# Input stage: zeroing of the stacked-query buffer spread over the Vector and Scalar engines, and one mask constant removed

A Trainium2 kernel in raw Bass, reviewed for correctness before it was run.

## The reference

~~~python
import numpy as np
import jax
import jax.numpy as jnp
def _softmax(x, axis=-1):
    return jax.nn.softmax(x, axis=axis)
def _gelu(x):
    return jax.nn.gelu(x, approximate=True)
def _silu(x):
    return jax.nn.silu(x)
def _sigmoid(x):
    return jax.nn.sigmoid(x)
def _layernorm(x, axis=-1, eps=1e-05):
    m = jnp.mean(x, axis=axis, keepdims=True)
    v = jnp.var(x, axis=axis, keepdims=True)
    return (x - m) / jnp.sqrt(v + eps)
def _scatter_add(tgt, idx, src, axis=0):
    return tgt.at[idx].add(src)
def _segment_sum(src, seg, n):
    return jax.ops.segment_sum(src, seg, n)
kernel_name = 'mk_recurrent_d2_jaxref_r8_5a699d'
def setup_inputs(seed: int=0):
    np.random.seed(seed)
    _w = jnp.asarray
    def _L0_attn_setup():
        import math
        import jax, jax.numpy as jnp
        import numpy as np
        B, T, D = (2, 256, 256)
        NH, NKV = (32, 8)
        HD = D // NH
        key = jax.random.key(seed)
        kx, kq, kk, kv, ko = jax.random.split(key, 5)
        s = 1.0 / math.sqrt(D)
        return {'x': jax.random.normal(kx, (B, T, D), dtype=jnp.float32), 'wq': jax.random.normal(kq, (D, NH * HD), dtype=jnp.float32) * s, 'wk': jax.random.normal(kk, (D, NKV * HD), dtype=jnp.float32) * s, 'wv': jax.random.normal(kv, (D, NKV * HD), dtype=jnp.float32) * s, 'wo': jax.random.normal(ko, (NH * HD, D), dtype=jnp.float32) * s}
    _L0_attn_in = _L0_attn_setup()
    def _L0_ffn_setup():
        import jax, jax.numpy as jnp
        import numpy as np
        NUM_EXPERTS = 32
        TOP_K = 4
        HIDDEN = 256
        INTER = 96
        key = jax.random.key(seed)
        k1, k2, k3, k4 = jax.random.split(key, 4)
        hidden_states = jax.random.normal(k1, (4, 64, HIDDEN), dtype=jnp.float32)
        gate = jax.random.normal(k2, (HIDDEN, NUM_EXPERTS), dtype=jnp.float32) * 0.02
        gate_up_proj = jax.random.normal(k3, (NUM_EXPERTS, HIDDEN, 2 * INTER), dtype=jnp.float32) * 0.02
        down_proj = jax.random.normal(k4, (NUM_EXPERTS, INTER, HIDDEN), dtype=jnp.float32) * 0.02
        return {'hidden_states': hidden_states, 'gate': gate, 'gate_up_proj': gate_up_proj, 'down_proj': down_proj}
    _L0_ffn_in = _L0_ffn_setup()
    def _L1_attn_setup():
        import jax, jax.numpy as jnp
        import numpy as np
        NV, NK, DK, DV, KC = (32, 16, 128, 128, 4)
        EPS = 1e-06
        def _silu(x):
            return x * jax.nn.sigmoid(x)
        def _l2norm(x):
            return x * jax.lax.rsqrt(jnp.sum(x * x, axis=-1, keepdims=True) + EPS)
        def _gated_delta_rule(q, k, v, g, beta):
            tm = lambda x: jnp.moveaxis(x, 1, 0)
            B, T, H = (q.shape[0], q.shape[1], q.shape[2])
            S0 = jnp.zeros((B, H, q.shape[-1], v.shape[-1]), q.dtype)
            def step(S, xs):
                qt, kt, vt, gt, bt = xs
                S = S * jnp.exp(gt)[..., None, None]
                kS = jnp.einsum('bhk,bhkv->bhv', kt, S)
                S = S + bt[..., None, None] * kt[..., :, None] * (vt - kS)[..., None, :]
                o = jnp.einsum('bhk,bhkv->bhv', qt, S)
                return (S, o)
            _, o = jax.lax.scan(step, S0, (tm(q), tm(k), tm(v), tm(g), tm(beta)))
            return jnp.moveaxis(o, 0, 1)
        key = jax.random.key(seed)
        ks = jax.random.split(key, 10)
        B, T, D = (2, 512, 256)
        key_dim, value_dim = (NK * DK, NV * DV)
        conv_dim = 2 * key_dim + value_dim
        s = 0.02
        return {'hidden_states': jax.random.normal(ks[0], (B, T, D), jnp.float32), 'W_qkv': jax.random.normal(ks[1], (D, conv_dim), jnp.float32) * s, 'W_z': jax.random.normal(ks[2], (D, value_dim), jnp.float32) * s, 'W_b': jax.random.normal(ks[3], (D, NV), jnp.float32) * s, 'W_a': jax.random.normal(ks[4], (D, NV), jnp.float32) * s, 'conv_w': jax.random.normal(ks[5], (conv_dim, KC), jnp.float32) * 0.2, 'dt_bias': jnp.ones((NV,), jnp.float32), 'A_log': jnp.log(jax.random.uniform(ks[6], (NV,), jnp.float32, 0.5, 16.0)), 'norm_w': jnp.ones((DV,), jnp.float32), 'W_out': jax.random.normal(ks[7], (value_dim, D), jnp.float32) * s}
    _L1_attn_in = _L1_attn_setup()
    def _L1_ffn_setup():
        import jax, jax.numpy as jnp
        import numpy as np
        H = 256
        I = 176
        E = 8
        K = 2
        B, S = (2, 256)
        key = jax.random.key(seed)
        k0, k1, k2, k3, k4 = jax.random.split(key, 5)
        scale = 1.0 / np.sqrt(H)
        x = jax.random.normal(k0, (B, S, H), dtype=jnp.float32)
        Wr = jax.random.normal(k1, (H, E), dtype=jnp.float32) * scale
        Wg = jax.random.normal(k2, (E, H, I), dtype=jnp.float32) * scale
        Wu = jax.random.normal(k3, (E, H, I), dtype=jnp.float32) * scale
        Wd = jax.random.normal(k4, (E, I, H), dtype=jnp.float32) * (1.0 / np.sqrt(I))
        return {'x': x, 'Wr': Wr, 'Wg': Wg, 'Wu': Wu, 'Wd': Wd}
    _L1_ffn_in = _L1_ffn_setup()
    _d = {'L0_attn_x': _L0_attn_in['x'], 'L0_attn_wq': _L0_attn_in['wq'], 'L0_attn_wk': _L0_attn_in['wk'], 'L0_attn_wv': _L0_attn_in['wv'], 'L0_attn_wo': _L0_attn_in['wo'], 'L0_ffn_gate': _L0_ffn_in['gate'], 'L0_ffn_gate_up_proj': _L0_ffn_in['gate_up_proj'], 'L0_ffn_down_proj': _L0_ffn_in['down_proj'], 'L1_attn_W_qkv': _L1_attn_in['W_qkv'], 'L1_attn_W_z': _L1_attn_in['W_z'], 'L1_attn_W_b': _L1_attn_in['W_b'], 'L1_attn_W_a': _L1_attn_in['W_a'], 'L1_attn_conv_w': _L1_attn_in['conv_w'], 'L1_attn_dt_bias': _L1_attn_in['dt_bias'], 'L1_attn_A_log': _L1_attn_in['A_log'], 'L1_attn_norm_w': _L1_attn_in['norm_w'], 'L1_attn_W_out': _L1_attn_in['W_out'], 'L1_ffn_Wr': _L1_ffn_in['Wr'], 'L1_ffn_Wg': _L1_ffn_in['Wg'], 'L1_ffn_Wu': _L1_ffn_in['Wu'], 'L1_ffn_Wd': _L1_ffn_in['Wd']}
    _x0 = _d['L0_attn_x']
    _d['L0_attn_x'] = jax.random.normal(jax.random.fold_in(jax.random.key(seed), 1), (1, 1024, 256), dtype=_x0.dtype)
    del _x0
    return _d
def reference(L0_attn_x, L0_attn_wq, L0_attn_wk, L0_attn_wv, L0_attn_wo, L0_ffn_gate, L0_ffn_gate_up_proj, L0_ffn_down_proj, L1_attn_W_qkv, L1_attn_W_z, L1_attn_W_b, L1_attn_W_a, L1_attn_conv_w, L1_attn_dt_bias, L1_attn_A_log, L1_attn_norm_w, L1_attn_W_out, L1_ffn_Wr, L1_ffn_Wg, L1_ffn_Wu, L1_ffn_Wd):
    def _L0_attn_ref(x, wq, wk, wv, wo):
        import math
        import jax, jax.numpy as jnp
        import numpy as np
        B, T, D = (2, 256, 256)
        NH, NKV = (32, 8)
        HD = D // NH
        bsz, seqlen, _ = x.shape
        q = (x @ wq).reshape(bsz, seqlen, NH, HD).transpose(0, 2, 1, 3)
        k = (x @ wk).reshape(bsz, seqlen, NKV, HD).transpose(0, 2, 1, 3)
        v = (x @ wv).reshape(bsz, seqlen, NKV, HD).transpose(0, 2, 1, 3)
        rep = NH // NKV
        k = jnp.repeat(k, rep, axis=1)
        v = jnp.repeat(v, rep, axis=1)
        att = jnp.einsum('bhqd,bhkd->bhqk', q.astype(jnp.float32), k.astype(jnp.float32)) / math.sqrt(HD)
        mask = jnp.triu(jnp.ones((seqlen, seqlen), dtype=bool), k=1)
        att = jnp.where(mask[None, None, :, :], -jnp.inf, att)
        att = jax.nn.softmax(att, axis=-1)
        y = jnp.einsum('bhqk,bhkd->bhqd', att, v.astype(jnp.float32)).astype(q.dtype)
        y = y.transpose(0, 2, 1, 3).reshape(bsz, seqlen, NH * HD)
        return y @ wo
    def _L0_ffn_ref(hidden_states, gate, gate_up_proj, down_proj):
        import jax, jax.numpy as jnp
        import numpy as np
        NUM_EXPERTS = 32
        TOP_K = 4
        HIDDEN = 256
        INTER = 96
        batch_size = hidden_states.shape[0]
        x = hidden_states.reshape(-1, HIDDEN)
        num_tokens = x.shape[0]
        router_logits = jnp.einsum('TD,DE->TE', x, gate)
        routing_weights = jax.nn.softmax(router_logits.astype(jnp.float32), axis=-1)
        top_k_weights, top_k_indices = jax.lax.top_k(routing_weights, TOP_K)
        top_k_weights = top_k_weights / top_k_weights.sum(axis=-1, keepdims=True)
        top_k_weights = top_k_weights.astype(x.dtype)
        router_weights = jnp.zeros((num_tokens, NUM_EXPERTS), dtype=x.dtype)
        token_indices = jnp.broadcast_to(jnp.arange(num_tokens)[:, None], top_k_indices.shape)
        router_weights = router_weights.at[token_indices, top_k_indices].set(top_k_weights)
        gate_up = jnp.einsum('TD,EDF->TEF', x, gate_up_proj)
        g, u = jnp.split(gate_up, 2, axis=-1)
        gated = u * jax.nn.silu(g)
        next_states = jnp.einsum('TEF,EFD->TED', gated, down_proj)
        next_states = (next_states * router_weights[..., None]).sum(axis=1)
        return next_states.reshape(batch_size, -1, HIDDEN)
    def _L1_attn_ref(hidden_states, W_qkv, W_z, W_b, W_a, conv_w, dt_bias, A_log, norm_w, W_out):
        import jax, jax.numpy as jnp
        import numpy as np
        NV, NK, DK, DV, KC = (32, 16, 128, 128, 4)
        EPS = 1e-06
        def _silu(x):
            return x * jax.nn.sigmoid(x)
        def _l2norm(x):
            return x * jax.lax.rsqrt(jnp.sum(x * x, axis=-1, keepdims=True) + EPS)
        def _gated_delta_rule(q, k, v, g, beta):
            tm = lambda x: jnp.moveaxis(x, 1, 0)
            B, T, H = (q.shape[0], q.shape[1], q.shape[2])
            S0 = jnp.zeros((B, H, q.shape[-1], v.shape[-1]), q.dtype)
            def step(S, xs):
                qt, kt, vt, gt, bt = xs
                S = S * jnp.exp(gt)[..., None, None]
                kS = jnp.einsum('bhk,bhkv->bhv', kt, S)
                S = S + bt[..., None, None] * kt[..., :, None] * (vt - kS)[..., None, :]
                o = jnp.einsum('bhk,bhkv->bhv', qt, S)
                return (S, o)
            _, o = jax.lax.scan(step, S0, (tm(q), tm(k), tm(v), tm(g), tm(beta)))
            return jnp.moveaxis(o, 0, 1)
        B, T, D = hidden_states.shape
        key_dim, value_dim = (NK * DK, NV * DV)
        mixed = hidden_states @ W_qkv
        z = (hidden_states @ W_z).reshape(B, T, NV, DV)
        beta = jax.nn.sigmoid(hidden_states @ W_b)
        a = hidden_states @ W_a
        g = -jnp.exp(A_log) * jax.nn.softplus(a + dt_bias)
        xp = jnp.pad(mixed, ((0, 0), (KC - 1, 0), (0, 0)))
        conv = sum((xp[:, i:i + T, :] * conv_w[:, i] for i in range(KC)))
        mixed = _silu(conv)
        q, k, v = jnp.split(mixed, [key_dim, 2 * key_dim], axis=-1)
        q = q.reshape(B, T, NK, DK)
        k = k.reshape(B, T, NK, DK)
        v = v.reshape(B, T, NV, DV)
        rep = NV // NK
        q = jnp.repeat(q, rep, axis=2)
        k = jnp.repeat(k, rep, axis=2)
        q = _l2norm(q) * DK ** (-0.5)
        k = _l2norm(k)
        o = _gated_delta_rule(q, k, v, g, beta)
        var = jnp.mean(o * o, axis=-1, keepdims=True)
        o = o * jax.lax.rsqrt(var + 1e-06) * norm_w * _silu(z)
        return o.reshape(B, T, value_dim) @ W_out
    def _L1_ffn_ref(x, Wr, Wg, Wu, Wd):
        import jax, jax.numpy as jnp
        import numpy as np
        H = 256
        I = 176
        E = 8
        K = 2
        B, S = (2, 256)
        router_logits = jnp.einsum('bsh,he->bse', x, Wr)
        probs = jax.nn.softmax(router_logits.astype(jnp.float32), axis=-1)
        topk_w, topk_idx = jax.lax.top_k(probs, K)
        topk_w = topk_w / jnp.sum(topk_w, axis=-1, keepdims=True)
        onehot = jax.nn.one_hot(topk_idx, E, dtype=topk_w.dtype)
        combine = jnp.einsum('bsk,bske->bse', topk_w, onehot)
        g = jnp.einsum('bsh,ehi->besi', x, Wg)
        u = jnp.einsum('bsh,ehi->besi', x, Wu)
        h = jax.nn.silu(g) * u
        y = jnp.einsum('besi,eih->besh', h, Wd)
        out = jnp.einsum('bse,besh->bsh', combine.astype(x.dtype), y)
        return out
    x = L0_attn_x
    xn = _layernorm(x, axis=-1)
    s = _L0_attn_ref(xn, L0_attn_wq, L0_attn_wk, L0_attn_wv, L0_attn_wo)
    g = _silu(_L0_ffn_ref(xn, L0_ffn_gate, L0_ffn_gate_up_proj, L0_ffn_down_proj))
    x = x + s * g
    xn = _layernorm(x, axis=-1)
    s = _L1_attn_ref(xn, L1_attn_W_qkv, L1_attn_W_z, L1_attn_W_b, L1_attn_W_a, L1_attn_conv_w, L1_attn_dt_bias, L1_attn_A_log, L1_attn_norm_w, L1_attn_W_out)
    g = _silu(_L1_ffn_ref(xn, L1_ffn_Wr, L1_ffn_Wg, L1_ffn_Wu, L1_ffn_Wd))
    x = x + s * g
    return x
_drawn_inputs = setup_inputs
def setup_inputs(seed=0):
    import zlib
    import numpy as np
    out = dict(_drawn_inputs(seed))
    spreads = {'L1_attn_dt_bias': (1.0, 0.6), 'L1_attn_norm_w': (1.0, 0.6)}
    factors = {'L0_attn_wq': 8.0,
     'L0_attn_wk': 8.0,
     'L0_attn_wv': 8.0,
     'L0_attn_wo': 8.0,
     'L0_ffn_gate': 8.0,
     'L0_ffn_gate_up_proj': 8.0,
     'L0_ffn_down_proj': 8.0,
     'L1_attn_W_qkv': 4.528,
     'L1_attn_W_z': 4.567,
     'L1_attn_W_b': 8.0,
     'L1_attn_W_a': 8.0,
     'L1_attn_conv_w': 4.551,
     'L1_attn_A_log': 8.0,
     'L1_attn_W_out': 4.544,
     'L1_ffn_Wr': 5.241,
     'L1_ffn_Wg': 4.948,
     'L1_ffn_Wu': 4.63,
     'L1_ffn_Wd': 4.614}
    for name, (base, spread) in spreads.items():
        noise = np.random.default_rng([zlib.crc32(name.encode()), seed]).standard_normal(out[name].shape)
        drawn = base * np.exp(spread * noise) if base else spread * noise
        out[name] = jnp.asarray(drawn.astype(out[name].dtype))
    for name, factor in factors.items():
        out[name] = (out[name] * factor).astype(out[name].dtype)
    return out
~~~

## The kernel before

This version passed the check below.

Parts that the change does not touch are left out, as marked.

~~~python
from contextlib import ExitStack
import numpy as np
import concourse.bass as bass
from concourse import mybir
ALU = mybir.AluOpType
ACT = mybir.ActivationFunctionType
AX = mybir.AxisListType
F32 = mybir.dt.float32
BF16 = mybir.dt.bfloat16
I32 = mybir.dt.int32
P = 128
T, D = 1024, 256
NC = T // P
KT = D // P
HALF = 512
NH, NKV, HD = 32, 8, 8
REP = NH // NKV
E0, TOP0, F0 = 32, 4, 96
G0 = 4
TILES0 = G0 * F0 // P
E1, TOP1, F1 = 8, 2, 176
TILES1 = E1 * F1 // P
ESEL = 32
NV, NK, DK = 32, 16, 128
TAPS = 4
LEVELS = 7
UNITS = 2 * NC
NEG = -1e30
PAIRS = [(0, 0), (0, 1), (1, 0), (1, 1), (0, 2), (2, 0)]
QROWS = HD * len(PAIRS)
SCALE = float(HD) ** -0.5
LN_EPS = 1e-5
# ... lines 33 to 57 left out
def pool_rsqrt_var(nc, pool, step, mv, rstd, minus_half, s_var, s_rstd):
    pool.wait_ge(s_var, 1)
    step.link(nc.gpsimd.tensor_scalar(rstd[:, 0:NC], mv[:, :, 1], LN_EPS, None, ALU.add))
    nc.gpsimd.tensor_tensor(rstd[:, 0:NC], rstd[:, 0:NC], minus_half[:, 0:1].broadcast_to([P, NC]),
                            ALU.pow).then_inc(s_rstd, 1)
def pool_expert_rows(nc, step, sel, width, experts):
# ... lines 64 to 69 left out
def dve_route(dve, step, logits, n_exp, k, rev, w, b, s_logit, s_exp, w3b, w3f):
# ... lines 71 to 73 left out
    def col(ap):
        return ap[:, :].unsqueeze(2).broadcast_to(all_e)
    step.link(dve.tensor_reduce(r1[:, :], logits, AX.X, ALU.max))
    dve.tensor_tensor(lg[:, :, 0:n_exp], logits, col(r1), ALU.subtract).then_inc(s_logit, 1)
# ... lines 78 to 82 left out
    for n in range(k):
        step.link(dve.tensor_reduce(r1[:, :], left[:, :, 0:n_exp], AX.X, ALU.max))
        step.link(dve.tensor_tensor(pick[:, :, 0:n_exp], left[:, :, 0:n_exp], col(r1), ALU.is_equal))
        step.link(dve.tensor_tensor(pick[:, :, 0:n_exp], pick[:, :, 0:n_exp],
                                    rev[:, 0:n_exp].unsqueeze(1).broadcast_to(all_e), ALU.mult))
        step.link(dve.tensor_reduce(ix[:, :], pick[:, :, 0:n_exp], AX.X, ALU.max))
        step.link(dve.tensor_tensor(pick[:, :, 0:n_exp], pick[:, :, 0:n_exp], col(ix), ALU.is_equal))
        step.link(dve.scalar_tensor_tensor(out=left[:, :, 0:n_exp], in0=pick[:, :, 0:n_exp], scalar=-4.0,
                                           in1=left[:, :, 0:n_exp], op0=ALU.mult, op1=ALU.add))
    step.link(dve.tensor_scalar(pick[:, :, 0:n_exp], left[:, :, 0:n_exp], 0.0, None, ALU.is_lt))
    step.link(dve.tensor_tensor(acc[:, :, 0:n_exp], pick[:, :, 0:n_exp], pr[:, :, 0:n_exp], ALU.mult))
    step.link(dve.tensor_reduce(r1[:, :], acc[:, :, 0:n_exp], AX.X, ALU.add))
    step.link(dve.reciprocal(r1[:, :], r1[:, :]))
    step.link(dve.tensor_tensor(acc[:, :, 0:n_exp], acc[:, :, 0:n_exp], col(r1), ALU.mult))
    for part in range(3):
        at = slice(ESEL * part, ESEL * part + n_exp)
        step.link(dve.tensor_copy(w3b[:, :, at], acc[:, :, 0:n_exp]))
        step.link(dve.tensor_copy(w3f[:, :, at], w3b[:, :, at]))
        if part < 2:
            step.link(dve.tensor_tensor(acc[:, :, 0:n_exp], acc[:, :, 0:n_exp], w3f[:, :, at], ALU.subtract))
def build(nc, x, w_attn, w_o, gate0, gu0, down0, w_conv, w_tap, w_z, w_out, w_ba, dt_bias, a_log, norm_w,
          router1, gu1, down1, out):
    with ExitStack() as ctx:
        m = Memory()
        def sb(name, shape, dt=F32):
            return ctx.enter_context(nc.sbuf_tensor(name, shape, dt))
        m.ps = ctx.enter_context(nc.psum_tensor("ps", [P, 8, HALF], F32))
        m.x = sb("x_nat", [P, NC, D])
        m.xn = sb("xn_nat", [P, NC, D])
        m.xnT = sb("xnT", [P, KT, T])
        m.ident = sb("ident", [P, P])
        m.identb = sb("identb", [P, P], BF16)
        m.upto = sb("upto", [P, P])
        m.after = sb("after", [P, P])
        m.ones = sb("ones", [P, P])
        m.future = sb("future", [P, P], BF16)
        m.lmask = sb("lmask", [P, LEVELS, P // 2])
        m.pair_mask = sb("pair_mask", [P, P // 2, 2])
        m.minus_half = sb("minus_half", [P, 1])
        m.plus_half = sb("plus_half", [P, 1])
        m.rev = sb("rev", [P, E0])
        m.yacc = sb("yacc", [P, NC, D])
        m.st = sb("bn_st", [P, NC, 6])
        m.mv = sb("bn_mv", [P, NC, 2])
        m.rstd = sb("rstd", [P, NC])
        with ExitStack() as l0:
            def sb0(name, shape, dt=F32):
                return l0.enter_context(nc.sbuf_tensor(name, shape, dt))
            m.sel0 = sb0("sel0", [P, E0 * F0], BF16)
            m.wT3 = sb0("wT3", [P, T], BF16)
            m.qst = sb0("q_stack", [P, NH, T], BF16)
            m.kst = sb0("k_stack", [P, NKV, T], BF16)
            m.vaug = sb0("v_aug", [P, NKV, NC, 32])
            m.w_o = sb0("w_o", [P, KT, D])
            m.mpart = sb0("m_part", [P, NC, NH, 2])
            stage_inputs(nc, m, x, w_attn, w_o, gate0)
            stage_moe0_and_maxima(nc, m, gu0, down0)
            stage_attention(nc, m)
        m.beta = sb("beta", [P, NV + 2, NC])
        m.g = sb("g", [P, NV + 2, NC])
        m.eg = sb("decays", [P, 3, NV + 2, NC])
        m.neg_egc = sb("neg_egc", [P, NV + 2, NC])
        m.taps = sb("taps", [P, NK + 2, 4, TAPS])
        m.norm_w = sb("norm_w_half", [P, 1])
        with ExitStack() as l1:
            m.sel1 = l1.enter_context(nc.sbuf_tensor("sel1", [P, E1 * F1], BF16))
            m.wT3 = l1.enter_context(nc.sbuf_tensor("l1_wT3", [P, T], BF16))
            stage_l1_inputs(nc, m, router1, w_ba, dt_bias, a_log, norm_w, w_tap)
            stage_moe1(nc, m, gu1, down1)
        stage_delta(nc, m, w_conv, w_z, w_out)
        stage_store(nc, m, out)
def stage_inputs(nc, m, x, w_attn, w_o, gate0):
    with ExitStack() as ctx:
        def sb(name, shape, dt=F32):
            return ctx.enter_context(nc.sbuf_tensor(name, shape, dt))
        def sem(name):
            return ctx.enter_context(nc.semaphore(name))
        ps = m.ps
        NQ, NKC = NH * HD, NKV * HD
        wa = sb("w_attn_sb", [P, KT, NQ + 2 * NKC + E0])
        qp = sb("q_parts", [P, 3, KT, T], BF16)
        kp = sb("k_parts", [NKC, 3, T], BF16)
        rest = sb("rest", [P, 2, T])
        irev = sb("irev", [P, E0], I32)
        route = [sb(f"route{i}", [P, NC, E0]) for i in range(5)]
        route_col = [sb(f"route_col{i}", [P, NC]) for i in range(2)]
        w3b = sb("w3b", [P, NC, 3 * ESEL], BF16)
        w3f = sb("w3f", [P, NC, 3 * ESEL])
        scratch_q = nc.dram_tensor("scratch_q", [3, NQ, T], BF16).ap()
        scratch_k = nc.dram_tensor("scratch_k", [3, NKC, T], BF16).ap()
        in_x, in_w, in_wo = sem("in_x"), sem("in_w"), sem("in_wo")
        s_const, s_ident = sem("const_made"), sem("ident_made")
        s_var, s_rstd, s_xn, s_tr, s_xnT = sem("var"), sem("rstd"), sem("xn_made"), sem("xn_transposed"), sem("xnT_made")
        s_proj = sem("projected")
        s_parts = sem("parts_split")
        s_stored, s_stacked, s_zero = sem("parts_stored"), sem("stacks_loaded"), sem("stacks_zeroed")
        s_dve, s_pool = sem("dve_steps"), sem("pool_steps")
        s_logit, s_exp = sem("logits_shifted"), sem("exp_made")
        s_w3zero = sem("w3_zeroed")
        s_w3, s_wt, s_wT3 = sem("w3_split"), sem("w3_transposed"), sem("wT3_made")
        block = ctx.enter_context(nc.Block())
        @block.sync
        def _(sp):
            sp.dma_start(m.x[:], x.rearrange("b (c p) d -> p (b c) d", p=P)).then_inc(in_x, 16)
            sp.dma_start(wa[:, :, 0:NQ + 2 * NKC], w_attn.rearrange("(k p) n -> p k n", p=P)).then_inc(in_w, 16)
            sp.dma_start(wa[:, :, NQ + 2 * NKC:], gate0.rearrange("(k p) n -> p k n", p=P)).then_inc(in_w, 16)
            sp.dma_start(m.w_o[:], w_o.rearrange("(k p) n -> p k n", p=P)).then_inc(in_wo, 16)
            sp.wait_ge(s_parts, 3)
            sp.dma_start(scratch_k.rearrange("s c t -> c s t"), kp[:]).then_inc(s_stored, 16)
            for k in range(KT):
                for part in range(3):
                    sp.dma_start(scratch_q[part, k * P:(k + 1) * P, :], qp[:, part, k, :]).then_inc(s_stored, 16)
            sp.wait_ge(s_stored, 16 * 7)
            sp.wait_ge(s_zero, 2)
            for r, (a, b) in enumerate(PAIRS):
                rows = slice(HD * r, HD * (r + 1))
                sp.dma_start(m.qst[rows, :, :], scratch_q[a].rearrange("(h d) t -> d h t", d=HD)).then_inc(s_stacked, 16)
                sp.dma_start(m.kst[rows, :, :], scratch_k[b].rearrange("(h d) t -> d h t", d=HD)).then_inc(s_stacked, 16)
            sp.wait_ge(s_stacked, 32 * len(PAIRS))
            sp.wait_ge(in_wo, 16)
        @block.gpsimd
        def _(pool):
            step = Chain(pool, s_pool)
            g = nc.gpsimd
            def select(ap, op, base, pattern, cm, fill):
                step.link(g.affine_select(out=ap, in_=ap, compare_op=op, fill=fill, base=base,
                                          pattern=pattern, channel_multiplier=cm))
            step(g.memset(m.minus_half[:], -0.5))
            step(g.memset(m.plus_half[:], 0.5))
            step.link(g.memset(m.ident[:], 0.0))
            select(m.ident[:], ALU.not_equal, 0, [[-1, P]], 1, 1.0)
            g.tensor_copy(m.identb[:], m.ident[:]).then_inc(s_ident, 1)
            pool_rsqrt_var(nc, pool, step, m.mv, m.rstd, m.minus_half, s_var, s_rstd)
            step(g.memset(m.mpart[:], NEG))
            step(g.iota(irev[:], pattern=[[-1, E0]], base=E0, channel_multiplier=0))
            step(g.memset(m.upto[:], 1.0))
            step(g.memset(m.after[:], 1.0))
            step(g.memset(m.ones[:], 1.0))
            step(g.memset(m.future[:], 0.0))
            step(g.memset(m.lmask[:], 1.0))
            step(g.memset(m.pair_mask[:], 0.0))
            step(g.memset(m.sel0[:], 1.0))
            step.wait()
            step(g.tensor_copy(m.rev[:], irev[:]))
            step.link(g.memset(m.kst[:], 0.0))
            step.link(g.memset(m.kst[32:64, :, :], 1.0))
            select(m.kst[32:64, :, :], ALU.is_ge, QROWS + 2 - 32, [[0, NKV], [0, T]], -1, 0.0)
            pool.sem_inc(s_zero, 1)
            g.memset(w3f[:], 0.0).then_inc(s_w3zero, 1)
            select(m.upto[:], ALU.is_ge, 0, [[1, P]], -1, 0.0)
            select(m.after[:], ALU.is_ge, -1, [[-1, P]], 1, 0.0)
            select(m.future[:], ALU.is_ge, 0, [[1, P]], -1, NEG)
            select(m.pair_mask[:, :, 1], ALU.not_equal, 0, [[-2, P // 2]], 1, -1.0)
            for lv in range(LEVELS):
                s = 1 << lv
                ap = m.lmask[:, lv, :].rearrange("p (b s) -> p b s", s=s)
                select(ap, ALU.is_ge, -s, [[-2 * s, P // (2 * s)], [0, s]], 1, 0.0)
                select(ap, ALU.is_ge, 2 * s - 1, [[2 * s, P // (2 * s)], [0, s]], -1, 0.0)
            pool_expert_rows(nc, step, m.sel0, F0, E0)
        @block.vector
        def _(dve):
            step = Chain(dve, s_dve)
            dve.wait_ge(in_x, 16)
            dve_layer_norm(dve, step, m.x, m.st, m.mv, m.xn, s_var, s_rstd, m.rstd)
            step.wait()
            dve.memset(m.qst[:], 0.0).then_inc(s_zero, 1)
            step.link(dve.memset(m.vaug[:], 0.0))
            step.link(dve.memset(m.vaug[:, :, :, HD:HD + 1], 1.0))
            for n in range(3):
                dve.wait_ge(s_proj, n + 1)
                rows = P if n < 2 else NKC
                banks = slice(4 + 2 * n, 6 + 2 * n) if n < 2 else slice(0, 2)
                src = ps[0:rows, banks, :].rearrange("p b n -> p (b n)")
                parts = [qp[:, s, n, :] if n < 2 else kp[:, s, :] for s in range(3)]
                step.link(dve.tensor_copy(parts[0], src))
                step.link(dve.tensor_tensor(rest[0:rows, 0, :], src, parts[0], ALU.subtract))
                step.link(dve.tensor_copy(parts[1], rest[0:rows, 0, :]))
                dve.tensor_tensor(parts[2], rest[0:rows, 0, :], parts[1], ALU.subtract).then_inc(s_parts, 1)
                dve.wait_ge(s_parts, n + 1)
            dve.wait_ge(s_proj, 4)
            step(dve.tensor_copy(m.vaug[:, :, :, 0:HD].rearrange("p g c d -> p c g d"),
                                 ps[:, 2, :].rearrange("p (c g d) -> p c g d", c=NC, d=HD)))
            dve.wait_ge(s_proj, 5)
            dve.wait_ge(s_w3zero, 1)
            dve_route(dve, step, ps[:, 3, 0:NC * E0].rearrange("p (c e) -> p c e", e=E0), E0, TOP0, m.rev,
                      route, route_col, s_logit, s_exp, w3b, w3f)
            dve.sem_inc(s_w3, 1)
        @block.tensor
        def _(pe):
            pe.wait_ge(s_ident, 1)
            pe.wait_ge(s_dve, 2 * NC)
            for k in range(KT):
                for c in range(NC):
                    mm = pe.transpose(ps[:, 2 * k + c // 4, (c % 4) * P:(c % 4 + 1) * P],
                                      m.xn[:, c, k * P:(k + 1) * P], m.ident[:])
                mm.then_inc(s_tr, 1)
            pe.wait_ge(in_w, 32)
            pe.wait_ge(s_xnT, 2)
            for n in range(2):
                for h in range(2):
                    for k in range(KT):
                        mm = pe.matmul(ps[:, 4 + 2 * n + h, :], wa[:, k, n * P:(n + 1) * P],
                                       m.xnT[:, k, h * HALF:(h + 1) * HALF], start=k == 0, stop=k == KT - 1)
                mm.then_inc(s_proj, 1)
            for h in range(2):
                for k in range(KT):
                    mm = pe.matmul(ps[0:NKC, h, :], wa[:, k, NQ:NQ + NKC],
                                   m.xnT[:, k, h * HALF:(h + 1) * HALF], start=k == 0, stop=k == KT - 1)
            mm.then_inc(s_proj, 1)
            for bank, a, n in ((2, NQ + NKC, NKC), (3, NQ + 2 * NKC, E0)):
                for c in range(NC):
                    for k in range(KT):
                        mm = pe.matmul(ps[:, bank, c * n:(c + 1) * n], m.xnT[:, k, c * P:(c + 1) * P],
                                       wa[:, k, a:a + n], start=k == 0, stop=k == KT - 1)
                mm.then_inc(s_proj, 1)
            pe.wait_ge(s_w3, 1)
            pe.wait_ge(s_parts, 3)
            for c in range(NC):
                mm = pe.transpose(ps[0:3 * ESEL, c // 4, (c % 4) * P:(c % 4 + 1) * P], w3f[:, c, :], m.ident[:])
            mm.then_inc(s_wt, 1)
        @block.scalar
        def _(act):
            for k in range(KT):
                act.wait_ge(s_tr, k + 1)
                nc.scalar.copy(m.xnT[:, k, :], ps[:, 2 * k:2 * k + 2, :].rearrange("p b n -> p (b n)")).then_inc(s_xnT, 1)
            act.wait_ge(s_logit, 1)
            nc.scalar.activation(route[1][:], route[0][:], ACT.Exp).then_inc(s_exp, 1)
            act.wait_ge(s_wt, 1)
            nc.scalar.copy(m.wT3[0:3 * ESEL, :], ps[0:3 * ESEL, 0:2, :].rearrange("p b n -> p (b n)")).then_inc(s_wT3, 1)
            act.wait_ge(s_wT3, 1)
def stage_moe0_and_maxima(nc, m, gu0, down0):
    PASSES = E0 // G0
    FW = G0 * F0
    SBANKS = REP * 12
    NJ = 2 * TILES0
    with ExitStack() as ctx:
        def sb(name, shape, dt=F32):
            return ctx.enter_context(nc.sbuf_tensor(name, shape, dt))
        def sem(name):
            return ctx.enter_context(nc.semaphore(name))
        ps = m.ps
        wgu = sb("w_gate_up", [P, KT, 2, FW])
        wd = sb("w_down", [P, TILES0, D])
        th = sb("tanh_g", [P, 2, HALF])
        hid = sb("hidden", [P, TILES0, T])
        gs = sb("gate_silu", [P, 2, HALF])
        neg_m = sb("neg_m", [P, NC, NH])
        m3f = sb("m3f", [P, NC, 3, NH])
        m3b = sb("m3b", [P, NC, 3, NH], BF16)
        mT3 = sb("mT3", [3 * NH, T], BF16)
        scratch_m = nc.dram_tensor("scratch_m", [3, NH, T], BF16).ap()
        s_wgu, s_wd = sem("w_gate_up_in"), sem("w_down_in")
        s_gu, s_w, s_th = sem("gate_up_made"), sem("weight_row_made"), sem("tanh_made")
        s_gs, s_hu, s_h = sem("gate_silu_made"), sem("hidden_unscaled"), sem("hidden_made")
        s_dn, s_y = sem("down_made"), sem("down_added")
        s_sc, s_max = sem("scores_made"), sem("scores_maxed")
# ... lines 339 to 347 left out
        def _(sp):
# ... lines 349 to 355 left out
            sp.wait_ge(s_mst, 16)
            sp.dma_start(m.qst[QROWS:QROWS + 3, :, :], scratch_m).then_inc(s_mld, 16)
            sp.wait_ge(s_mld, 16)
        @block.tensor
        def _(pe):
            pe.sem_inc(s_gu, 1)
            pe.sem_inc(s_dn, 1)
            with pe.Fori(0, PASSES) as i:
                n_bank = 0
                order = [(hh, b) for hh in range(REP) for b in score_banks(hh)]
                def score_bank():
# ... lines 367 to 370 left out
                    diag = half * HALF + cols == (qt + 1) * P
                    mm = pe.matmul(ps[:, bank, 0:cols], m.qst[:, bass.ds(i * REP + hh, 1), qt * P:(qt + 1) * P],
                                   m.kst[:, bass.ds(i, 1), half * HALF:half * HALF + cols],
                                   start=True, stop=not diag)
# ... lines 375 to 414 left out
            for c in range(NC):
                mm = pe.transpose(ps[0:3 * NH, c // 4, (c % 4) * P:(c % 4 + 1) * P],
                                  m3f[:, c, :, :].rearrange("p s h -> p (s h)"), m.ident[:])
            mm.then_inc(s_mt, 1)
        @block.scalar
        def _(act):
# ... lines 421 to 425 left out
            act.wait_ge(s_mt, 1)
            nc.scalar.copy(mT3[:], ps[0:3 * NH, 0:2, :].rearrange("p b n -> p (b n)")).then_inc(s_mT3, 1)
        @block.vector
        def _(dve):
# ... lines 430 to 494 left out
def stage_attention(nc, m):
    with ExitStack() as ctx:
        def sb(name, shape, dt=F32):
            return ctx.enter_context(nc.sbuf_tensor(name, shape, dt))
        def sem(name):
            return ctx.enter_context(nc.semaphore(name))
# ... lines 501 to 504 left out
        w_yn = m.xn
        inv = sb("inv_sum", [P, NC, NH])
        yT = m.xnT
        tanh_y = m.oT[:, 0:2, :].rearrange("p g (c d) -> p (g c) d", d=D)
# ... lines 509 to 512 left out
        UN = NC * REP
        @block.tensor
        def _(pe):
            pe.sem_inc(s_pv, 2)
            with pe.Fori(0, NKV) as i:
# ... lines 518 to 531 left out
                for kt in range(NC):
                    cols = T - kt * P
                    for h in range(REP):
# ... lines 535 to 538 left out
                        while done < cols:
                            w = min(HALF, cols - done)
                            mm = pe.matmul(ps[:, b0 + done // HALF, 0:w], m.kst[:, bass.ds(i, 1), kt * P:(kt + 1) * P],
                                           m.qst[:, bass.ds(i * REP + h, 1), kt * P + done:kt * P + done + w],
                                           start=True, stop=done > 0)
                            if done == 0:
# ... lines 545 to 572 left out
        def _(act):
# ... lines 574 to 584 left out
            act.wait_ge(s_yt, 1)
            nc.scalar.copy(yT[:].rearrange("p k t -> p (k t)"), ps[:, 4:8, :].rearrange("p b n -> p (b n)")).then_inc(s_yT, 1)
            nc.scalar.activation(tanh_y, m.yacc[:], ACT.Tanh, scale=0.5).then_inc(s_inv, 1)
        @block.vector
        def _(dve):
# ... lines 590 to 597 left out
            for c in range(NC):
# ... lines 599 to 601 left out
                dve.tensor_tensor(w_yn[:, c, :].rearrange("p (h d) -> p h d", d=HD), src[:, :, 0:HD],
                                  inv[:, c, :].unsqueeze(2).broadcast_to([P, NH, HD]), ALU.mult).then_inc(s_yn, 1)
            dve.wait_ge(s_inv, 1)
            step.link(dve.scalar_tensor_tensor(out=m.yacc[:], in0=tanh_y, scalar=1.0, in1=m.yacc[:], op0=ALU.add, op1=ALU.mult))
# ... lines 606 to 609 left out
def stage_store(nc, m, out):
    with ExitStack() as ctx:
        s_out = ctx.enter_context(nc.semaphore("out_stored"))
# ... lines 613 to 617 left out
def stage_l1_inputs(nc, m, router1, w_ba, dt_bias, a_log, norm_w, w_tap):
    with ExitStack() as ctx:
        def sb(name, shape, dt=F32):
            return ctx.enter_context(nc.sbuf_tensor("l1_" + name, shape, dt))
        def sem(name):
            return ctx.enter_context(nc.semaphore(name))
# ... lines 624 to 635 left out
        s_var, s_rstd, s_tr, s_xnT, s_proj = sem("var"), sem("rstd"), sem("xn_transposed"), sem("xnT_made"), sem("projected")
        s_dve, s_pool, s_zero = sem("dve_steps"), sem("pool_steps"), sem("w3_zeroed")
        s_logit, s_exp, s_w3, s_wt, s_wT3 = (sem("logits_shifted"), sem("exp_made"), sem("w3_split"), sem("w3_transposed"),
                                             sem("wT3_made"))
# ... lines 640 to 643 left out
        def _(sp):
            sp.dma_start(wr[:, :, 0:E1], router1.rearrange("(k p) n -> p k n", p=P)).then_inc(in_w, 16)
            sp.dma_start(wr[:, :, E1:], w_ba.rearrange("(k p) n -> p k n", p=P)).then_inc(in_w, 16)
            sp.dma_start(dtb[:], dt_bias.broadcast_to([P, NV])).then_inc(in_w, 16)
            sp.dma_start(alg[:], a_log.broadcast_to([P, NV])).then_inc(in_w, 16)
            sp.dma_start(nw[:], norm_w).then_inc(in_w, 16)
            sp.dma_start(tap[:].rearrange("p a b c -> p (a b c)"), w_tap).then_inc(in_w, 16)
        @block.gpsimd
        def _(pool):
            step = Chain(pool, s_pool)
            nc.gpsimd.memset(w3f[:], 0.0).then_inc(s_zero, 1)
            pool_rsqrt_var(nc, pool, step, m.mv, m.rstd, m.minus_half, s_var, s_rstd)
            step.link(nc.gpsimd.memset(m.sel1[:], 1.0))
# ... lines 657 to 683 left out
        def _(act):
            for k in range(KT):
                act.wait_ge(s_tr, k + 1)
                nc.scalar.copy(m.xnT[:, k, :], ps[:, 2 * k:2 * k + 2, :].rearrange("p b n -> p (b n)")).then_inc(s_xnT, 1)
            act.wait_ge(s_ab, 1)
            nc.scalar.activation(m.beta[:, 0:NV, :], m.beta[:, 0:NV, :], ACT.Exp, scale=-1.0).then_inc(s_eab, 1)
# ... lines 690 to 696 left out
            act.wait_ge(s_wt, 1)
            nc.scalar.copy(m.wT3[0:3 * ESEL, :], ps[0:3 * ESEL, 0:2, :].rearrange("p b n -> p (b n)")).then_inc(s_wT3, 1)
        @block.vector
        def _(dve):
# ... lines 701 to 710 left out
            step.link(dve.tensor_copy(beta, ba[:, 0:NV, :]))
            step.link(dve.tensor_tensor(za[:], ba[:, NV:, :], dtb[:].unsqueeze(2).broadcast_to(full), ALU.add))
            step.link(dve.scalar_tensor_tensor(out=sa[:], in0=za[:], scalar=-1.0, in1=za[:], op0=ALU.mult, op1=ALU.min))
            dve.sem_inc(s_ab, 1)
# ... lines 715 to 727 left out
            step.link(dve.scalar_tensor_tensor(out=pol[:], in0=za[:], scalar=0.0, in1=pol[:], op0=ALU.max, op1=ALU.add))
            step.link(dve.tensor_tensor(pol[:], pol[:], alg[:].unsqueeze(2).broadcast_to(full), ALU.mult))
            step.link(dve.tensor_scalar(g, pol[:], -1.0, -110.0, ALU.mult, ALU.max))
            dve.tensor_copy(m.g[:, NV:, :], m.g[:, 0:2, :]).then_inc(s_g, 1)
            dve.wait_ge(s_zero, 1)
            dve_route(dve, step, ps[:, 4, 0:NC * E1].rearrange("p (c e) -> p c e", e=E1), E1, TOP1, m.rev,
                      route, route_col, s_logit, s_exp, w3b, w3f)
# ... lines 735 to 738 left out
def stage_moe1(nc, m, gu1, down1):
    with ExitStack() as ctx:
        def sb(name, shape, dt=F32):
            return ctx.enter_context(nc.sbuf_tensor("l1_" + name, shape, dt))
        def sem(name):
            return ctx.enter_context(nc.semaphore(name))
# ... lines 745 to 820 left out
BLK = 16
NB = P // BLK
FIRST = 4
DOUBLINGS = [(lv, e) for lv in range(FIRST, LEVELS) for e in range(2)]
ND = len(DOUBLINGS)
SUBS = 2 * BLK - 1
SUB_BANKS = [(0, (0, 1)), (1, (2, 3)), (2, (4, 5, 6)), (3, (7, 8, 9, 10, 11)), (4, (12, 13, 14))]
def stage_delta(nc, m, w_conv, w_z, w_out):
    with ExitStack() as ctx:
        def sb(name, shape, dt=F32):
            return ctx.enter_context(nc.sbuf_tensor(name, shape, dt))
        def sem(name):
            return ctx.enter_context(nc.semaphore(name))
# ... lines 834 to 847 left out
        NAMES = {n: i for i, n in enumerate(("a1", "a1_after", "egc_rq", "neg_egc", "etot"))}
# ... lines 849 to 902 left out
        KS_BANK, W_BANK = (0, 2), (1, 7)
# ... lines 904 to 924 left out
        def _(pe):
# ... lines 926 to 973 left out
            with pe.Fori(0, NK) as i:
                pe.wait_ge(s_gm, i + 1)
                for b in range(4):
                    if b == 3:
                        pe.wait_ge(s_o, i * NC + 1)
                    pe.matmul(ps[:, b, :], m.after[:], chunks(gm_q[:, b // 2, 4 * (b % 2):4 * (b % 2) + 4, :]),
                              start=True, stop=False)
                    mm = pe.matmul(ps[:, b, :], m.identb[:], m.future[:].unsqueeze(1).broadcast_to([P, 4, P]),
                                   start=False, stop=True)
                    mm.then_inc(s_d, 1)
# ... lines 984 to 1096 left out
        def _(act):
            def copy_raw(r, n):
# ... lines 1099 to 1104 left out
                at = TAPS - 1 + (n % 2) * HALF
                nc.scalar.copy(raw[:, n // 2, at:at + HALF], ps[:, 6 + n % 2, :]).then_inc(s_raw, 1)
            def tanh_conv(r, t):
                act.wait_ge(s_conv, r * 4 + t + 1)
# ... lines 1109 to 1115 left out
            def copy_kq(r):
                act.wait_ge(s_cvd, r * 4 + 2)
                for n in range(2):
                    op = nc.scalar.copy(kq[:, :, n, :], cv[:, 1 - n, :].rearrange("p (c i) -> p c i", i=P))
                op.then_inc(s_kq, 1)
            def variance(i, c):
# ... lines 1122 to 1141 left out
            with act.Fori(0, NK) as i:
# ... lines 1143 to 1146 left out
                act.wait_ge(s_kt, i * 3 + 1)
                nc.scalar.copy(chunks(knat[:]), two_banks(4)).then_inc(s_kn, 1)
                tanh_z(i, 1)
                act.wait_ge(s_u, i * 4 + 4)
                uu = u[:].rearrange("p e c i -> p (e c) i")
                for q in range(4):
                    rows = slice(32 * q, 32 * q + 32)
                    nc.scalar.copy(u32[rows].rearrange("p u t i -> p u (t i)"), uu[rows, :, rows]).then_inc(s_u32, 1)
                for n in range(4):
                    turn_out(i, n)
# ... lines 1157 to 1160 left out
                for e in range(2):
                    act.wait_ge(s_qt, i * 2 + e + 1)
                    nc.scalar.copy(chunks(gm_q[:, e]), two_banks(2 * e)).then_inc(s_q, 1)
                tanh_conv(i + 1, 0)
                for n, (lv, e) in enumerate(DOUBLINGS):
# ... lines 1166 to 1172 left out
                    act.wait_ge(s_t, i * ND + n + 1)
                    nc.scalar.copy(chunks(e_p[:, e]), two_banks(2 + 2 * e)).then_inc(s_pt, 1)
                    if e == 1 and lv < LEVELS - 1:
                        copy_raw(i + 1, 2 * (lv - FIRST) + 5)
# ... lines 1177 to 1204 left out
        def _(pool):
# ... lines 1206 to 1208 left out
            def gmask(r):
                gsrc = m.g[:, 0:2, :] if isinstance(r, int) else m.g[:, bass.ds(2 * r, 2), :]
                g.tensor_tensor(gm_q[:], m.upto[:].unsqueeze(1).unsqueeze(1).broadcast_to([P, 2, NC, P]),
                                gsrc.unsqueeze(3).broadcast_to([P, 2, NC, P]), ALU.mult).then_inc(s_gm, 1)
            def rsqrts(r):
                pool.wait_ge(s_sse, r + 1)
                g.tensor_tensor(rn[:], ss[:], m.minus_half[:, 0:1].unsqueeze(2).broadcast_to([P, 2, NC]), ALU.pow).then_inc(s_rn, 1)
                g.tensor_tensor(irk[:], ss[:, 1, :], m.plus_half[:, 0:1].broadcast_to([P, NC]), ALU.pow).then_inc(s_irk, 1)
            def scalars(r):
                step = Chain(pool, s_pool, r * 2)
# ... lines 1219 to 1223 left out
                step.link(g.tensor_tensor(rs[:, 1, :], rn[:, 1, :], rn[:, 1, :], ALU.mult))
                rk2 = rs[:, 1, :].unsqueeze(1).broadcast_to(both)
                rq = rs[:, 0, :].unsqueeze(1).broadcast_to(both)
                g.tensor_tensor(scal[:, NAMES["a1"]], m.beta[:, heads, :], rk2, ALU.mult).then_inc(s_sc, 1)
                pool.wait_ge(s_sc, r * 5 + 1)
# ... lines 1229 to 1243 left out
            fix.n = 4
            fix(eye[:], ALU.not_equal, 0, [[-BLK, NB], [-1, BLK]], 1, 1.0)
            fix(bmask[:], ALU.is_ge, 0, [[-BLK, NB]], 1, 0.0)
            fix(bmask[:], ALU.is_ge, BLK - 1, [[BLK, NB]], -1, 0.0)
            assert fix.n == 7
            gmask(0)
            for b in range(NB):
                ap = row[:, :, b * BLK:(b + 1) * BLK]
                g.affine_select(out=ap, in_=ap, compare_op=ALU.not_equal, fill=1.0, base=-BLK * b,
                                pattern=[[-1, BLK], [0, BLK]], channel_multiplier=1).then_inc(s_init, 1)
            rsqrts(0)
# ... lines 1255 to 1258 left out
            with pool.Fori(0, NK) as i:
                pool.wait_ge(s_ch, i * SUBS + SUBS)
                pool.wait_ge(s_u, i * 4 + 4)
                g.tensor_tensor(e_p[:, 1].rearrange("p c (b i) -> p c b i", i=BLK),
                                pc[:, NC:, :].unsqueeze(2).broadcast_to([P, NC, NB, BLK]),
                                bmask[:].unsqueeze(1).unsqueeze(3).broadcast_to([P, NC, NB, BLK]), ALU.mult).then_inc(s_p1, 1)
                pool.wait_ge(s_t, i * ND + ND)
                gmask(i + 1)
# ... lines 1267 to 1279 left out
                pool.wait_ge(s_rr, i * 2 + 3)
                g.tensor_tensor(ro[:], ro[:], m.minus_half[:, 0:1].unsqueeze(2).broadcast_to([P, NC, 2]), ALU.pow).then_inc(s_rr, 1)
                pool.wait_ge(s_cvd, i * 4 + 8)
                passed()
                g.tensor_copy(tap[:], m.taps[:, bass.ds(i + 2, 1), :, :].rearrange("p a b c -> p (a b) c")).then_inc(s_taps, 1)
        @block.vector
        def _(dve):
# ... lines 1287 to 1336 left out
            with dve.Fori(0, NK) as i:
# ... lines 1338 to 1351 left out
                dve.wait_ge(s_oz, i * NC + NC)
                dve.tensor_tensor(og[:], og[:], ro[:].unsqueeze(3).broadcast_to([P, NC, 2, P]), ALU.mult).then_inc(s_og, 1)
                dve.wait_ge(s_u32, i * 4 + 4)
                dve.tensor_tensor(u32[:], u32[:], hmask[:].unsqueeze(1).unsqueeze(3).broadcast_to([P, UNITS, 2, BLK]),
                                  ALU.mult).then_inc(s_um, 1)
                dve.wait_ge(s_um, i + 1)
                dve.tensor_tensor(uc[:], u32[:, :, 0, :], u32[:, :, 1, :], ALU.add).then_inc(s_uc, 1)
                dve.wait_ge(s_irk, i + 1)
                for e in range(2):
                    dve.wait_ge(s_kt, i * 3 + e + 2)
                    dve.tensor_tensor(vnat[:, e], ps[:, (6, 4)[e]:(6, 4)[e] + 2, :].rearrange("p b (c n) -> p (b c) n", n=P),
                                      irk[:].unsqueeze(2).broadcast_to([P, NC, P]), ALU.mult).then_inc(s_vn, 1)
                for n in range(4):
                    add_out(i, n)
                    if n < 2:
                        silu_z(i, 2 + n)
                n = 1
                dve.tensor_copy(pc[:], eye1[:].unsqueeze(1).broadcast_to([P, UNITS, BLK])).then_inc(s_ch, 1)
                for b, (bank, ks) in enumerate(SUB_BANKS):
                    dve.wait_ge(s_rk, i * len(SUB_BANKS) + b + 1)
                    for k in ks:
# ... lines 1373 to 1375 left out
                        dve.tensor_tensor(term, ps[:, bank, at:at + UNITS * w].rearrange("p (u i) -> p u i", i=w),
                                          pc[:, :, k:k + 1].broadcast_to([P, UNITS, w]), ALU.mult).then_inc(s_ch, 1)
                        dve.wait_ge(s_ch, i * SUBS + n + 1)
                        dve.tensor_tensor(pc[:, :, k + 1:], pc[:, :, k + 1:], term, ALU.subtract).then_inc(s_ch, 1)
# ... lines 1380 to 1382 left out
                dve.tensor_tensor(e_p[:, 0].rearrange("p c (b i) -> p c b i", i=BLK),
                                  pc[:, 0:NC, :].unsqueeze(2).broadcast_to([P, NC, NB, BLK]),
                                  bmask[:].unsqueeze(1).unsqueeze(3).broadcast_to([P, NC, NB, BLK]), ALU.mult).then_inc(s_p0, 1)
                todo = ([(0, k) for k in range(TAPS)] + [(1, 0), (0, TAPS)] + [(1, k) for k in range(1, TAPS)]
                        + [(1, TAPS)] + [(2, k) for k in range(TAPS)] + [(3, 0), (3, 1), (3, 2), (2, TAPS), (3, 3), (3, TAPS)])
# ... lines 1388 to 1393 left out
                for lv in range(FIRST, LEVELS):
                    s, n0 = 1 << lv, 2 * (lv - FIRST)
                    for e in range(2):
                        dve.wait_ge(s_x, i * ND + n0 + e + 1)
                        mask = m.lmask[:, lv, :].unsqueeze(1).broadcast_to([P, NC, 64])
                        dve.tensor_tensor(xs[:, e], ps[:, e, :].rearrange("p (c n) -> p c n", c=NC), mask, ALU.mult).then_inc(s_xt, 1)
                        if e == 0:
# ... lines 1401 to 1451 left out
            dve.wait_ge(s_oz, NK * NC + NC)
            dve.tensor_tensor(og[:], og[:], ro[:].unsqueeze(3).broadcast_to([P, NC, 2, P]), ALU.mult).then_inc(s_og, 1)
            for n in range(4):
                add_out(NK, n)
# ... lines 1456 to 1460 left out
def kernel(**inputs):
# ... lines 1462 to 1488 left out
    for name, v in packed.items():
        v = _np.ascontiguousarray(v)
        arrays[f"in_{name}"] = v
        args.append(nc.dram_tensor(f"in_{name}", v.shape, _mybir.dt.from_np(v.dtype), kind="ExternalInput").ap())
    args.append(nc.dram_tensor("out_0", (1, 1024, 256), _mybir.dt.float32, kind="ExternalOutput").ap())
# ... lines 1494 to 1502 left out
~~~

## The change

The stacked-query buffer `m.qst` must be zero before the stack DMAs fill its first 48 partitions. The change splits one large Vector memset in three: a quarter of the heads is cleared while the input load is in flight, a quarter after the layer norm, and half by the Scalar engine copying from a broadcast zero column. The stack loader waits for all the parts and for the key-stack fill. The constant `pair_mask`, its memset and its select are dropped to save Pool time and SBUF.

~~~diff
--- before.py
+++ after.py
@@ -116,9 +116,8 @@
         m.after = sb("after", [P, P])
         m.ones = sb("ones", [P, P])
         m.future = sb("future", [P, P], BF16)
         m.lmask = sb("lmask", [P, LEVELS, P // 2])
-        m.pair_mask = sb("pair_mask", [P, P // 2, 2])
         m.minus_half = sb("minus_half", [P, 1])
         m.plus_half = sb("plus_half", [P, 1])
         m.rev = sb("rev", [P, E0])
         m.yacc = sb("yacc", [P, NC, D])
@@ -163,8 +162,10 @@
         qp = sb("q_parts", [P, 3, KT, T], BF16)
         kp = sb("k_parts", [NKC, 3, T], BF16)
         rest = sb("rest", [P, 2, T])
         irev = sb("irev", [P, E0], I32)
+        zero = sb("zero", [P, 1])
+        QZ = NH // 4
         route = [sb(f"route{i}", [P, NC, E0]) for i in range(5)]
         route_col = [sb(f"route_col{i}", [P, NC]) for i in range(2)]
         w3b = sb("w3b", [P, NC, 3 * ESEL], BF16)
         w3f = sb("w3f", [P, NC, 3 * ESEL])
@@ -177,9 +178,9 @@
         s_parts = sem("parts_split")
         s_stored, s_stacked, s_zero = sem("parts_stored"), sem("stacks_loaded"), sem("stacks_zeroed")
         s_dve, s_pool = sem("dve_steps"), sem("pool_steps")
         s_logit, s_exp = sem("logits_shifted"), sem("exp_made")
-        s_w3zero = sem("w3_zeroed")
+        s_w3zero, s_zero1 = sem("w3_zeroed"), sem("zero_made")
         s_w3, s_wt, s_wT3 = sem("w3_split"), sem("w3_transposed"), sem("wT3_made")
         block = ctx.enter_context(nc.Block())
         @block.sync
         def _(sp):
@@ -192,9 +193,9 @@
             for k in range(KT):
                 for part in range(3):
                     sp.dma_start(scratch_q[part, k * P:(k + 1) * P, :], qp[:, part, k, :]).then_inc(s_stored, 16)
             sp.wait_ge(s_stored, 16 * 7)
-            sp.wait_ge(s_zero, 2)
+            sp.wait_ge(s_zero, 4)
             for r, (a, b) in enumerate(PAIRS):
                 rows = slice(HD * r, HD * (r + 1))
                 sp.dma_start(m.qst[rows, :, :], scratch_q[a].rearrange("(h d) t -> d h t", d=HD)).then_inc(s_stacked, 16)
                 sp.dma_start(m.kst[rows, :, :], scratch_k[b].rearrange("(h d) t -> d h t", d=HD)).then_inc(s_stacked, 16)
@@ -206,8 +207,9 @@
             g = nc.gpsimd
             def select(ap, op, base, pattern, cm, fill):
                 step.link(g.affine_select(out=ap, in_=ap, compare_op=op, fill=fill, base=base,
                                           pattern=pattern, channel_multiplier=cm))
+            g.memset(zero[:], 0.0).then_inc(s_zero1, 1)
             step(g.memset(m.minus_half[:], -0.5))
             step(g.memset(m.plus_half[:], 0.5))
             step.link(g.memset(m.ident[:], 0.0))
             select(m.ident[:], ALU.not_equal, 0, [[-1, P]], 1, 1.0)
@@ -219,9 +221,8 @@
             step(g.memset(m.after[:], 1.0))
             step(g.memset(m.ones[:], 1.0))
             step(g.memset(m.future[:], 0.0))
             step(g.memset(m.lmask[:], 1.0))
-            step(g.memset(m.pair_mask[:], 0.0))
             step(g.memset(m.sel0[:], 1.0))
             step.wait()
             step(g.tensor_copy(m.rev[:], irev[:]))
             step.link(g.memset(m.kst[:], 0.0))
@@ -231,9 +232,8 @@
             g.memset(w3f[:], 0.0).then_inc(s_w3zero, 1)
             select(m.upto[:], ALU.is_ge, 0, [[1, P]], -1, 0.0)
             select(m.after[:], ALU.is_ge, -1, [[-1, P]], 1, 0.0)
             select(m.future[:], ALU.is_ge, 0, [[1, P]], -1, NEG)
-            select(m.pair_mask[:, :, 1], ALU.not_equal, 0, [[-2, P // 2]], 1, -1.0)
             for lv in range(LEVELS):
                 s = 1 << lv
                 ap = m.lmask[:, lv, :].rearrange("p (b s) -> p b s", s=s)
                 select(ap, ALU.is_ge, -s, [[-2 * s, P // (2 * s)], [0, s]], 1, 0.0)
@@ -241,12 +241,13 @@
             pool_expert_rows(nc, step, m.sel0, F0, E0)
         @block.vector
         def _(dve):
             step = Chain(dve, s_dve)
+            dve.memset(m.qst[:, 0:QZ, :], 0.0).then_inc(s_zero, 1)
             dve.wait_ge(in_x, 16)
             dve_layer_norm(dve, step, m.x, m.st, m.mv, m.xn, s_var, s_rstd, m.rstd)
             step.wait()
-            dve.memset(m.qst[:], 0.0).then_inc(s_zero, 1)
+            dve.memset(m.qst[:, QZ:2 * QZ, :], 0.0).then_inc(s_zero, 1)
             step.link(dve.memset(m.vaug[:], 0.0))
             step.link(dve.memset(m.vaug[:, :, :, HD:HD + 1], 1.0))
             for n in range(3):
                 dve.wait_ge(s_proj, n + 1)
@@ -304,8 +305,12 @@
         def _(act):
             for k in range(KT):
                 act.wait_ge(s_tr, k + 1)
                 nc.scalar.copy(m.xnT[:, k, :], ps[:, 2 * k:2 * k + 2, :].rearrange("p b n -> p (b n)")).then_inc(s_xnT, 1)
+            act.wait_ge(s_zero1, 1)
+            for h in range(2 * QZ, NH):
+                op = nc.scalar.copy(m.qst[:, h, :], zero[:].broadcast_to([P, T]))
+            op.then_inc(s_zero, 1)
             act.wait_ge(s_logit, 1)
             nc.scalar.activation(route[1][:], route[0][:], ACT.Exp).then_inc(s_exp, 1)
             act.wait_ge(s_wt, 1)
             nc.scalar.copy(m.wT3[0:3 * ESEL, :], ps[0:3 * ESEL, 0:2, :].rearrange("p b n -> p (b n)")).then_inc(s_wT3, 1)
~~~

## The check

The check is the build for the chip, then a run in the instruction-level simulator with its race detector on. The run must end, and the outputs must be finite and agree with the reference within bounds. The ways it can end:

A. it passes
B. a data race: two accesses to the same memory (SBUF, PSUM or DRAM) that nothing orders, a PSUM bank conflict among them
C. a semaphore race: a wait that different increments can meet, or an increment or clear that is not ordered with a wait and can change what the wait sees
D. deadlock or hang: instructions wait on each other for ever, whether the build finds the cycle, the simulator stops, or the run times out
E. NaN or inf turns up in an output or on the way
F. wrong values: finite, but they differ from the reference by more than the check allows
G. a read of memory that was never written or still holds another tile's data, or an access out of bounds
H. the build refuses the kernel: no space, an operand or instruction that the hardware rules do not allow, or a check of the builder such as low-precision accumulation
I. the chip stops the program with an error

## The review, before the run

**Coverage of `m.qst`.** `QZ = NH // 4` is 8. The Vector engine clears `m.qst[:, 0:QZ, :]` (heads 0–7) and `m.qst[:, QZ:2 * QZ, :]` (heads 8–15). The Scalar engine loops over `range(2 * QZ, NH)`, heads 16–31. All 32 heads, all 128 partitions and all 1024 columns are written once, with no overlap. The matmuls in the next stage contract over every partition of `m.qst`, so a gap would read unwritten memory; there is none.

**Count on `s_zero`.** There are two Vector increments, one Scalar increment (`op.then_inc(s_zero, 1)` after the loop) and one from Pool (`pool.sem_inc(s_zero, 1)` after the `m.kst` fill). That makes four, against `sp.wait_ge(s_zero, 4)`. Four is the whole total, so no subset can release the wait early. No other wait on `s_zero` exists in this stage, and none of its increments is in a loop.

**Sixteen copies, one increment.** Only the copy for head 31 signals. Scalar executes in strict FIFO order, and the Trainium skill's PSUM page says an update attached to an engine instruction fires on its completion. The passing version already depends on this in `copy_kq`, where two Scalar copies write different parts of `kq` and only the last has `op.then_inc(s_kq, 1)`. The new loop has the same shape.

**The `zero` column.** Pool writes it as its first instruction, with `then_inc(s_zero1, 1)`. Scalar waits with `act.wait_ge(s_zero1, 1)` before reading it. Its slot is released at the end of the stage; Scalar's later `wT3` copy is awaited by `act.wait_ge(s_wT3, 1)`, so the reads are finished by then.

**DMA writes after the clears.** The stack DMAs write `m.qst[rows, :, :]` only after the wait for 4, so all three clearing writes precede them. SP then waits for `s_stacked`, and the stage ends before PE reads the buffer.

**Early Vector memset.** It runs before `dve.wait_ge(in_x, 16)`, touches only `m.qst`, and nothing else uses that buffer yet. It does not go through `step`, so PE's `pe.wait_ge(s_dve, 2 * NC)` still counts the same layer-norm steps.

**Pool chain.** Two counted steps disappear and the `zero` memset is not counted. `Chain` numbers its own steps, and no other engine in this stage waits on `s_pool`. The `lmask` selects still follow the earlier `step.wait()`.

**Deadlock.** Scalar waits for `s_tr`, then for Pool's first instruction, then does independent copies and only afterwards waits for `s_logit`. Neither the Vector nor the PE path to `s_logit` needs those copies. Pool's wait on `s_var` needs only the input DMA and Vector work. No cycle appears.

**Operands.** `zero[:].broadcast_to([P, T])` expands `[P, 1]`, as `minus_half[:, 0:1].broadcast_to([P, NC])` does elsewhere. Output `m.qst[:, h, :]` is `[P, T]` bf16 in SBUF, aligned, with no PSUM involved. The value is exactly zero, so numerics do not move.

**Space.** `pair_mask` frees 512 bytes per partition; `zero` needs 4 before padding. The stage totals roughly 176 KiB, below about 208 KiB usable.

**Least trusted place.** The removal of `m.pair_mask` matters if a left-out line still reads it; the build would then fail on a missing attribute. It held −1 on the first 2×2 pairs, which suits a triangular inversion that starts at level 0. The delta stage now starts its doublings at `FIRST = 4`, after a 16-wide substitution using `eye`, `bmask` and `hmask`. No displayed line uses it, so it looks dead.

Chances: A 93%, B 2%, C 1%, D 1%, E 0.5%, F 0.5%, G 0.5%, H 1.4%, I 0.1%.

Forecast: A

## The result

The version passed the check.

## Which parts matter

Each of these was run through the same check:

- the change without its part at lines 196 to 210 (from `sp.wait_ge(s_zero, 2)`) of the kernel before: failed with a data race ("RaceCondition: Single-core race (core 0) / WRITE(k_stack) without proper synchronization with prior op WRITE(k_stack) which is Pool instruction #22, but this WRITE is only synchronized with Pool instructions through #12. The current op is SDMA packets on HWDGE queue of SP (qSPDynamicHW) engines 0,1,2,3,4,5,6,7 (#12 on engine 0). / Prior Instruction I-105 :  PL Memset out=[dt.bfloat16@k_stack_set:[[8192, 128], [1, 8192]]] mode=Const constant=0  update:S[pool_steps]++1")
- the change without its part at lines 248 to 308 (from `dve.memset(m.qst[:], 0.0).then_inc(s_zero, 1)`) of the kernel before: deadlocked ("DeadlockException: Deadlock detected! / simulate(): machine quiescent with 5 timeline(s) still parked — deadlock: /   core 0 I-410: parked on SemWait { wait: SyncWait { sync_type: semaphore, id: 97, ant_name: Some("barrier_Pool_Activation_PE_DVE_SP_release"), wait_mode: sem_ge_imm, wait_value: Some(1), wait_reg: None }, receive_overhead_ns: 4 }")

## Why

The buffers at risk are `m.qst` and `m.kst`. Each is cleared by compute engines and then partly overwritten by the stack DMAs. One count orders the clears before the DMAs: `sp.wait_ge(s_zero, 4)`.

Four increments exist, and none is in a loop:

- Vector gives two, one with `dve.memset(m.qst[:, 0:QZ, :], 0.0)` and one with `dve.memset(m.qst[:, QZ:2 * QZ, :], 0.0)`.
- Scalar gives one, with `op.then_inc(s_zero, 1)` after its loop.
- Pool gives one, with `pool.sem_inc(s_zero, 1)` after the `m.kst` fill.

The wait equals the whole total, so it holds only when every clear is done.

**A wait that is too low.** The run without the part at lines 196 to 210 kept `sp.wait_ge(s_zero, 2)`, and failed with a race on `WRITE(k_stack)`. The two Vector increments alone meet a wait for 2, so nothing ties the DMA to Pool's fill of `m.kst`. The message agrees: the prior write is Pool instruction #22, and the DMA is synchronized only through #12.

By the line numbers, that run also lost `g.memset(zero[:], 0.0).then_inc(s_zero1, 1)`. Scalar therefore could not pass `act.wait_ge(s_zero1, 1)` and never cleared heads 16 to 31. This fits `k_stack` being named and not `q_stack`. The run does not isolate the wait from the lost memset. A version with the memset present and only the wait left at 2 was not run.

**A wait that is too high.** The run without the part at lines 248 to 308 restored the single full memset after the layer norm and dropped Scalar's loop. The early Vector memset and the wait for 4 stayed. Vector then gives two increments and Pool one, three in all, so the wait for 4 cannot be met.

In code order, SP's wait stands after its scratch stores and before its stack DMAs, while the other engines run on to the end of the block. None of them depends on the stack DMAs. By the code, SP waits for a fourth increment that no instruction holds, and the others wait for SP at the barrier. The message shows five parked timelines and I-410 at `barrier_Pool_Activation_PE_DVE_SP_release`. It does not print SP's own wait, so that step comes from the count.

**Coverage.** `QZ` is 8. Vector clears heads 0–7 and 8–15, and `range(2 * QZ, NH)` gives Scalar heads 16–31. A wrong bound could leave heads unwritten, and later matmuls would then read unwritten memory (not run).

**Sixteen copies, one signal.** Only the copy of head 31 increments `s_zero`. The copies write disjoint heads on one engine, and the race detector accepted the pattern in the passing run. `copy_kq` already relied on the same shape.

**The zero column.** Pool's `then_inc(s_zero1, 1)` precedes Scalar's read through `act.wait_ge(s_zero1, 1)`. It is Pool's first instruction and waits on nothing. By the code, another path also orders the two: Pool's later `s_ident` increment, PE's wait on it, and Scalar's earlier waits on `s_tr`. A version without the `s_zero1` wait was not run.

**`pair_mask`.** The built kernel passed without the tensor, so no executed line needs it. Putting back only this removal was not run, and neither was leaving out only the early Vector memset. No run shows whether the change saves time.

## On a chip

The simulator accepted one increment after sixteen Scalar copies. On a chip this rests on the Trainium skill's PSUM page, which calls Scalar's queue strict FIFO and says that engine-attached updates fire on completion. Nothing shown measures the gain in time, or tries the copy from a column broadcast to 1024 elements on hardware.

## The review in hindsight

The review was right, and its deciding step was the count on `s_zero`: "Four is the whole total, so no subset can release the wait early." Both runs with a part left out turn on that number. With the wait at 2, Pool's fill loses its ordering; with three increments, the wait for 4 is never met.

The coverage argument and the note on the single Scalar signal also held. Its least trusted place, the removal of `m.pair_mask`, was a sensible choice because lines are left out; the pass closes it.

One limit is that it checked the final count but did not say which buffer a stale wait would expose. In the run that buffer was `m.kst`, which the change does not itself touch. With Scalar's copies present, a wait left at 2 would by the count also leave their half of `m.qst` unordered (not run).

## What to carry to other kernels

When one clearing write is split over several engines that share a semaphore, recount every increment and set the wait to the full total. A total that is too low lets some increments stand in for others, and the buffer that loses its ordering can be one the change never touched, as `k_stack` did here. A total above the increments that exist parks the waiter, and the tool may then name only the barrier where other engines stopped. Check as well that each increment comes after the writes it stands for have completed, and that the pieces cover the old extent.
